# A change to a kernel

A Trainium2 kernel in raw Bass. Each change is traced through the code before it is run; then its result is given, and at the end why.

## The inputs

From the reference program:

~~~python
kernel_name = 'mk_flamingo_gated_d1_seqx_r8_3654a6'
~~~

The reference program's inputs, by name, type and shape:

~~~text
x: float32 [8, 128, 256]
ctx_2048: float32 [8, 128, 256]
g_xattn: float32 [1]
g_ffn: float32 [1]
L0_xattn_w: float32 [256]
L0_xattn_u: float32 [256]
L0_ffn_SU_ug: float32 [256]
L0_ffn_SU_dp: float32 [1024]
L0_ffn_Wscale_ug: float32 [2048]
L0_ffn_Wscale_dp: float32 [256]
L0_ffn_W_up: float32 [1024, 256]
L0_ffn_W_gate: float32 [1024, 256]
L0_ffn_W_down: float32 [256, 1024]
~~~

## The kernel

This version passes the check below. Parts that the changes do not touch are left out, as marked.

~~~python
from contextlib import ExitStack
import concourse.bass as bass
from concourse import mybir
F32 = mybir.dt.float32
F32R = mybir.dt.float32r
ALU = mybir.AluOpType
ACT = mybir.ActivationFunctionType
P = 128
NB = 8
C = 256
INTER = 1024
CT = C // P
JT = INTER // P
GB = 2
NG = NB // GB
GT = GB * P
GROUPS = ((0,), (1,), (2,), (3,))
LAST = len(GROUPS) - 1
SLOTS = len(GROUPS) * JT
EPS = 1e-5
C_MAX, C_MIN = 56.0, -50.0
M_NEG, M_POS = 0.45, 0.05
SCALE_DP = INTER ** -0.5
V_W, V_U, V_SUG, V_SDP, V_SUP, V_SGATE, V_WDP, V_GATE = 0, 2, 4, 6, 14, 22, 30, 32
NV = 34
WARM = GT
NBANKS = 4
LAG = 6
WHOLE = (0, 1)
HELD = (0, 1)
RING = 4
NM = JT // 2
PE_STAGES = {
    -1: [("warm", 9), ("keys", 0), ("warm", 2), ("w", 0), ("center", 0), ("warm", 2), ("w_rest", 0), ("x_part", 0), ("w", 1), ("w", 2), ("keys", 1),
        ("w_rest", 1), ("w", 3), ("warm", 2), ("y_part", 0), ("w_rest", 2), ("ones", 0), ("w_rest", 3), ("keys", 2)],
    1: [("keys", 3)],
    2: [("m", 0), ("m", 1)],
    3: [("m", 2)],
    4: [("fwht", 1), ("m", 3)],
    5: [("ones", 1)],
    11: [("fwht", 2)],
    12: [("ones", 2)],
    19: [("fwht", 3)],
    21: [("ones", 3)],
}
ACT_STAGES = {
    -1: [("setup", 0), ("own", 0), ("decay", 0), ("keys", 0), ("ratio", 0), ("signs", 0), ("w_hi", 0), ("center", 0), ("recip", 0), ("w_lo", 0), ("w_hi", 1),
        ("w_hi", 2), ("w_lo", 1), ("w_hi", 4), ("keys", 1), ("w_hi", 3), ("w_hi", 5), ("square", 0), ("rstd2", 0), ("norm1", 2), ("f_hi", 0),
        ("w_lo", 2), ("keys", 2), ("w_lo", 3), ("recip", 1), ("keys", 3)],
    0: [("m_hi", 0)],
    1: [("m_hi", 1), ("w_hi", 6)],
    2: [("m_hi", 2), ("w_hi", 7)],
    4: [("square", 1), ("m_hi", 3)],
    5: [("exp_block", (("recip", 2), ("rstd2", 1))), ("f_hi", 1)],
    9: [("x_hi", 2)],
    11: [("square", 2)],
    12: [("exp_block", (("recip", 3), ("rstd2", 2))), ("f_hi", 2)],
    17: [("x_hi", 3)],
    19: [("square", 3)],
    20: [("exp_block", (("rstd2", 3),))],
    21: [("f_hi", 3)],
}
DVE_STAGES = {
    -1: [("stats1", 0), ("setup_rows", 0), ("norm1", 0), ("setup_shift", 0), ("stats1", 1), ("scan_a", 0), ("mix_den", 0),
        ("av", 0), ("scan_av", 0), ("mix_num", 0), ("estimate", 0), ("newton", 0), ("stats1", 2), ("stats1", 3),
        ("scan_a", 1), ("root", 0), ("f_scaled", 0), ("mix_den", 1), ("f_lo", 0), ("av", 1), ("scan_av", 1), ("mix_num", 1),
        ("outs", 0), ("estimate", 1), ("newton", 1), ("x1", 1)],
    0: [("m_lo", 0)],
    1: [("m_lo", 1), ("scan_a", 2)],
    2: [("mix_den", 2), ("m_lo", 2)],
    3: [("scan_av", 2)],
    4: [("m_lo", 3), ("mix_num", 2)],
    5: [("root", 1), ("f_scaled", 1), ("f_lo", 1), ("scan_a", 3), ("estimate", 2)],
    7: [("newton", 2), ("x1", 2)],
    8: [("mix_den", 3), ("scan_av", 3), ("mix_num", 3), ("x_lo", 2)],
    12: [("root", 2), ("f_scaled", 2), ("f_lo", 2)],
    15: [("estimate", 3)],
    16: [("newton", 3), ("x1", 3), ("x_lo", 3)],
    20: [("root", 3), ("f_scaled", 3)],
    21: [("f_lo", 3)],
}
POOL_STAGES = {
    -1: [("rstd1", 0), ("rstd1", 1), ("norm1", 1), ("fly", 0), ("error", 0), ("fly", 1), ("fly", 2), ("rstd1", 2), ("fly", 3), ("rstd1", 3),
        ("fly", 4), ("norm1", 3), ("fly", 6), ("fly", 5), ("fly", 7), ("error", 1), ("w_lo", 4), ("w_lo", 5)],
    1: [("av", 2), ("w_lo", 6)],
    2: [("w_lo", 7), ("av", 3)],
    4: [("x1_first", 0)],
    6: [("error", 2)],
    9: [("sum", 2)],
    11: [("error", 3)],
    18: [("sum", 3)],
}
def stages(table):
    return [item for q in range(-1, SLOTS) for item in table.get(q, [])]
def places(table, name):
    return [g for n, g in stages(table) if n == name]
def group(q):
    return q // JT
def width(q):
    return GT * len(GROUPS[group(q)])
FILLS = []
# ... lines 102 to 105 left out
INDEX = {item: n for n, item in enumerate(FILLS)}
HALVES = [item for item in FILLS if item[0] in ("gate", "up")]
FILLED = {item: n + 1 for n, item in enumerate(HALVES)}
W_HI, M_HI = (places(ACT_STAGES, n) for n in ("w_hi", "m_hi"))
W_FULL, W_REST = (places(PE_STAGES, n) for n in ("w", "w_rest"))
X_HI = places(ACT_STAGES, "x_hi")
M_FULL = places(PE_STAGES, "m")
SHARED = ("norm1", "av", "error", "w_lo", "m_lo", "fly", "x_lo")
ON_DVE = {n: places(DVE_STAGES, n) for n in SHARED}
ON_POOL = {n: places(POOL_STAGES, n) for n in SHARED}
ON_ACT = {n: places(ACT_STAGES, n) for n in SHARED}
def build(nc, x, xt, ct, rows, consts, weights, w_down, out):
    with ExitStack() as stack:
        def sb(name, shape, dt=F32):
            return stack.enter_context(nc.sbuf_tensor(name, shape, dt))
        def bank(name):
            return stack.enter_context(nc.psum_tensor(name, [P, 512], F32))
        def sem(name):
            return stack.enter_context(nc.semaphore(name))
        X = sb("X", [P, NB, C])
        XT = sb("XT", [P, NG, CT, GT])
        V = sb("V", [P, NG, CT, GB, P])
        VR = sb("VR", [1, C])
        HI = sb("HI", [P, 3 * P + NV])
        STEP = sb("STEP", [P, GT])
        STEPR = sb("STEPR", [P, GT], F32R)
        WPLUS = sb("WPLUS", [P, C], F32R)
        TG = sb("TG", [P, 2])
        DEC, SUMU, CUR, RATIO, MPOS, NEGM, OUTS = (sb(n, [P, CT]) for n in ("DEC", "SUMU", "CUR", "RATIO", "MPOS", "NEGM", "OUTS"))
        NHALF = sb("NHALF", [P, GB])
        EPSC = sb("EPSC", [P, 1])
        ONES = sb("ONES", [P, P])
        MEAN, OWN = (sb(n, [P, P], F32R) for n in ("MEAN", "OWN"))
        GG = sb("GG", [P, CT, CT, P], F32R)
        AT = sb("AT", [P, CT, CT, P], F32R)
        D0 = sb("D0", [P, CT, GB, P])
        ALPHA = sb("ALPHA", [P, JT])
        WN = sb("WN", [P, 2, JT, C])
        WTH = sb("WTH", [P, 2, JT, CT, P], F32R)
        WTL = sb("WTL", [P, 2, JT, CT, P], F32R)
        DN = sb("DN", [P, JT, C])
        NI = sb("NI", [P, P], F32R)
        DB = sb("DB", [P, JT, C])
        MH = sb("MH", [P, JT, C], F32R)
        ML = sb("ML", [P, JT, C], F32R)
        BS1 = sb("BS1", [P, NB, 6])
        MV1 = sb("MV1", [P, NB, 2])
        VE1, RS1, NM1, NMR = (sb(n, [P, NB]) for n in ("VE1", "RS1", "NM1", "NMR"))
        EA = sb("EA", [P, NG - len(HELD), CT, GB, P])
        SQ = sb("SQ", [P, CT * GT + 1])
        SP_ = sb("SP_", [P, CT * GT + 1])
        YT = sb("YT", [P, CT, GT])
        DEN, R0 = (sb(n, [P, 2, CT, GB, P]) for n in ("DEN", "R0"))
        XH = sb("XH", [P, CT, GT], F32R)
        XL = sb("XL", [P, CT, GT], F32R)
        FSQ = sb("FSQ", [P, CT, GT])
        FSUM = sb("FSUM", [P, GT])
        RR, RB = (sb(n, [P, GT]) for n in ("RR", "RB"))
        FN = sb("FN", [P, CT, GT])
        FH = sb("FH", [P, NG, CT, GT], F32R)
        FL = sb("FL", [P, NG, CT, GT], F32R)
        S = sb("S", [P, RING * GT])
        H = sb("H", [P, RING * GT])
        HH = sb("HH", [P, JT, 2 * GT], F32R)
        HL = sb("HL", [P, JT, 2 * GT], F32R)
        UG = [bank(f"UG{i}") for i in range(NBANKS)]
        OD = bank("OD")
        KZ = bank("KZ")
        FX = bank("FX")
        VB = bank("VB")
        HAD, NEG, IDENT, VT = HI[:, 0:P], HI[:, P:2 * P], HI[:, 2 * P:3 * P], HI[:, 3 * P:3 * P + NV]
# ... lines 177 to 179 left out
        const_in, row_in, down_in, stored = (sem(n) for n in ("const_in", "row_in", "down_in", "stored"))
        w_in = {(m, h): sem(f"w{m}{h}_in") for m in range(2) for h in range(2)}
        steps_set, plus_clear, pads, d_clear, half, eps_set, ones_set, own_set = (sem(n) for n in (
            "steps_set", "plus_clear", "pads", "d_clear", "half", "eps_set", "ones_set", "own_set"))
        tanh_gate, decay_low, c_ready, m_ready, ratio_ready, decay_set, alpha, outs = (sem(n) for n in (
            "tanh_gate", "decay_low", "c_ready", "m_ready", "ratio_ready", "decay_set", "alpha", "outs"))
        signs, wplus, steps_r, centers, at_ready = (sem(n) for n in (
            "signs", "wplus", "steps_r", "centers", "at_ready"))
        filled, m_full, m_hi, w_full, w_hi, w_left, ni_ready = (sem(n) for n in (
            "filled", "m_full", "m_hi", "w_full", "w_hi", "w_left", "ni_ready"))
        by_dve, by_pool, by_act = ({n: sem(f"{n}_{e}") for n in SHARED} for e in ("dve", "pool", "act"))
        stats1, mv1, ve1, nm1, rstd1, shifted, k_turned, a_ready = (sem(n) for n in (
            "stats1", "mv1", "ve1", "nm1", "rstd1", "shifted", "k_turned", "a_ready"))
        scanned_a, scanned_v, den_ready, av_ready, num_ready = (sem(n) for n in ("scanned_a", "scanned_v", "den_ready", "av_ready", "num_ready"))
        ln_ready, r0_ready, y0_ready, y_ready = (sem(n) for n in ("ln_ready", "r0_ready", "y0_ready", "y_ready"))
        x1_first, x1_ready, x_hi, f_full, squared, summed, v_full, log_ready, rr_ready = (sem(n) for n in (
            "x1_first", "x1_ready", "x_hi", "f_full", "squared", "summed", "v_full", "log_ready", "rr_ready"))
        e_ready, f_scaled, f_hi, f_lo = (sem(n) for n in ("e_ready", "f_scaled", "f_hi", "f_lo"))
        silu_ready, h_ready, h_hi, h_lo, down_full, out_ready = (sem(n) for n in (
            "silu_ready", "h_ready", "h_hi", "h_lo", "down_full", "out_ready"))
        def arrival(g):
            return min(g, 2)
        def total(g, t):
            if g == LAST:
                return (OD, KZ)[(g + t) % 2][:, 0:GT * len(GROUPS[g])]
            return (OD, KZ)[g % 2][:, t * GT:(t + 1) * GT]
        def fill(item):
            if item[0] == "m":
                return (KZ, VB)[M_FULL.index(item[1]) % 2]
            return UG[INDEX[item] % NBANKS]
        def ring(tile, q):
            n, places = width(q), RING * GT // width(q)
            return tile[:, q % places * n:(q % places + 1) * n]
        def before(q):
            return q - RING
        def gate_part(q):
            return fill(("up", q))[:, 0:GT] if width(q) == GT else fill(("gate", q))[:, :]
        def up_part(q):
            return fill(("up", q))[:, GT:2 * GT] if width(q) == GT else fill(("up", q))[:, :]
        def wait_bank_free(eng, item):
            if item[0] == "m":
                k = M_FULL.index(item[1])
                if k == 0:
                    eng.wait_ge(a_ready, NG)
                elif k == 1:
                    eng.wait_ge(e_ready, 3)
                else:
                    wait_shared(eng, "m_lo", M_FULL[k - 2])
                return
            n = INDEX[item] - NBANKS
            if n >= 0:
# ... lines 231 to 237 left out
        def wait_shared(eng, name, *items):
            for on, done in ((ON_DVE, by_dve), (ON_POOL, by_pool), (ON_ACT, by_act)):
                counts = [on[name].index(n) + 1 for n in items if n in on[name]]
                if counts:
                    eng.wait_ge(done[name], max(counts))
        def w_part(tile, n):
            m, j = n % 2, 2 * (n // 2)
            return tile[:, m, j:j + 2, :, :].rearrange("p j t q -> p (j t q)")
        def n_part(n):
            return WN[:, n % 2, 2 * (n // 2):2 * (n // 2) + 2, :].rearrange("p j c -> p (j c)")
        def m_part(tile, a):
            return tile[:, 2 * a:2 * a + 2, :].rearrange("p j c -> p (j c)")
        def exps(g):
            if g in HELD:
                return OD[:, :].rearrange("p (t b q) -> p t b q", t=CT, b=GB)
            return EA[:, g - len(HELD), :, :, :]
        def values(g):
            if g in HELD:
                return OD[:, :].rearrange("p (t b q) -> p t b q", t=CT, b=GB)
            return V[:, g, :, :, :]
        def states(tile):
            return tile[:, 0:CT * GT].rearrange("p (t b q) -> p t b q", t=CT, b=GB)
        def lanes(tile):
            return tile.rearrange("p t b q -> p (t b) q")
        def normalise(eng, g, done):
            eng.wait_ge(rstd1, g + 1)
            for b in range(GB):
                n = GB * g + b
                i = eng.tensor_scalar(X[:, n, :], X[:, n, :], MV1[:, n, 0:1], RS1[:, n:n + 1], ALU.subtract, ALU.mult)
            i.then_inc(done, 1)
        def multiply_values(eng, g, done):
            eng.wait_ge(ctx_in[arrival(g)], 16)
            if g in HELD:
                eng.wait_ge(den_ready, g + 1)
            else:
                eng.wait_ge(a_ready, g + 1)
            eng.tensor_tensor(lanes(values(g)), lanes(exps(g)), lanes(V[:, g, :, :, :]), ALU.mult).then_inc(done, 1)
        def reciprocal_error(eng, g, done):
            eng.wait_ge(r0_ready, g + 1)
            eng.tensor_tensor(lanes(DEN[:, g % 2, :, :, :]), lanes(DEN[:, g % 2, :, :, :]), lanes(R0[:, g % 2, :, :, :]), ALU.mult).then_inc(done, 1)
        def split_weight(eng, n, done):
            eng.wait_ge(w_hi, W_HI.index(n) + 1)
            src = fill(("w", n))[:, :] if n in W_FULL else n_part(n)
            eng.tensor_tensor(w_part(WTL, n), src, w_part(WTH, n).bitcast(F32), ALU.subtract).then_inc(done, 1)
        def split_x1(eng, g, done):
            eng.wait_ge(x_hi, X_HI.index(g) + 1)
            if X_HI.index(g):
                eng.wait_ge(f_full, g)
            eng.tensor_tensor(XL[:, :, :], XT[:, g, :, :], XH[:, :, :].bitcast(F32), ALU.subtract).then_inc(done, 1)
        def fly(eng, n, done):
            level, h, sign = n // 4, n // 2 % 2, n % 2
            half = slice(h * JT // 2, (h + 1) * JT // 2)
            if level:
                wait_shared(eng, "fly", 2 * h, 2 * h + 1)
                s, d = (a[:, half, :].rearrange("p (two r) c -> p two (r c)", two=2) for a in (DB, DN))
                eng.tensor_tensor(d[:, sign, :], s[:, 0, :], s[:, 1, :], ALU.subtract if sign else ALU.add).then_inc(done, 1)
            else:
                eng.wait_ge(down_in, 16)
                s, d = (a[:, half, :].rearrange("p (i two) c -> p i two c", two=2) for a in (DN, DB))
                eng.tensor_tensor(d[:, :, sign, :], s[:, :, 0, :], s[:, :, 1, :], ALU.subtract if sign else ALU.add).then_inc(done, 1)
        block = stack.enter_context(nc.Block())
        @block.sync
        def _(sp):
            def load_x(i):
                b = slice(GB * i, GB * (i + 1) if i < 2 else NB)
                sp.dma_start(X[:, b, :], x[:, b, :]).then_inc(x_in[i], 16)
            def load_xt(i):
                g = slice(i, i + 1 if i < 2 else NG)
                sp.dma_start(XT[:, g, :, :], xt[:, g, :, :]).then_inc(xt_in[i], 16)
            def load_ctx(i):
                g = slice(i, i + 1 if i < 2 else NG)
                sp.dma_start(V[:, g, :, :, :], ct[:, g, :, :, :]).then_inc(ctx_in[i], 16)
            def load_w(m, h):
                j = slice(h * JT // 2, (h + 1) * JT // 2)
                sp.dma_start(WN[:, m, j, :], weights[:, m, j, :]).then_inc(w_in[m, h], 16)
            load_x(0)
            sp.dma_start(VR[:, :], rows).then_inc(row_in, 16)
            sp.dma_start(HI[:, :], consts).then_inc(const_in, 16)
            load_x(1)
            load_ctx(0)
            load_w(0, 0)
            load_xt(0)
            sp.dma_start(DN[:, :, :], w_down).then_inc(down_in, 16)
            load_w(1, 0)
            load_x(2)
            load_w(0, 1)
            load_w(1, 1)
            load_ctx(1)
            load_xt(1)
            load_ctx(2)
            load_xt(2)
            for g in range(LAST):
                sp.wait_ge(out_ready, CT * (g + 1))
                sp.dma_start(out[:, g, :, :], XT[:, g, :, :]).then_inc(stored, 16)
            for t in range(CT):
                sp.wait_ge(out_ready, CT * LAST + t + 1)
                sp.dma_start(out[:, GROUPS[LAST][0]:NG, t, :], XT[:, GROUPS[LAST][0]:NG, t, :]).then_inc(stored, 16)
            sp.wait_ge(stored, 16 * (LAST + CT))
        @block.gpsimd
        def _(pool):
            pool.memset(ONES[:, :], 1.0 / C).then_inc(ones_set, 1)
            pool.memset(WPLUS[:, :].bitcast(F32), 0.0).then_inc(plus_clear, 1)
            pool.iota(STEP[:, :].rearrange("p (b q) -> p b q", b=GB), [[0, GB], [-1, P]], 0, 0, allow_small_or_imprecise_dtypes=True).then_inc(steps_set, 1)
            pool.wait_ge(steps_set, 1)
            pool.tensor_copy(STEPR[:, :], STEP[:, :]).then_inc(steps_r, 1)
            pool.memset(D0[:, :, :, :], 0.0).then_inc(d_clear, 1)
            pool.memset(NHALF[:, :], -0.5).then_inc(half, 1)
            pool.memset(MEAN[:, :].bitcast(F32), -1.0 / C).then_inc(ones_set, 1)
            pool.memset(SQ[:, 0:1], 0.0).then_inc(pads, 1)
            pool.memset(SP_[:, 0:1], 0.0).then_inc(pads, 1)
            pool.memset(EPSC[:, :], EPS * C).then_inc(eps_set, 1)
            def stage(name, g):
                if name == "rstd1":
                    pool.wait_ge(half, 1)
                    pool.wait_ge(ve1, g + 1)
                    pool.tensor_tensor(RS1[:, GB * g:GB * (g + 1)], VE1[:, GB * g:GB * (g + 1)], NHALF[:, :], ALU.pow).then_inc(rstd1, 1)
                elif name == "fly":
                    fly(pool, g, by_pool["fly"])
                elif name == "x1_first":
                    pool.wait_ge(f_full, 1)
                    pool.tensor_tensor(XT[:, 0, :, :], XT[:, 0, :, :], YT[:, :, :], ALU.add).then_inc(x1_first, 1)
                elif name == "norm1":
                    normalise(pool, g, by_pool["norm1"])
                elif name == "w_lo":
                    split_weight(pool, g, by_pool["w_lo"])
                elif name == "av":
                    multiply_values(pool, g, by_pool["av"])
                elif name == "error":
                    reciprocal_error(pool, g, by_pool["error"])
                elif name == "x_lo":
                    split_x1(pool, g, by_pool["x_lo"])
                elif name == "sum":
                    pool.wait_ge(squared, CT + g)
                    if g > 2:
                        pool.wait_ge(v_full, g)
                    pool.tensor_tensor(FSUM[:, :], FSQ[:, 0, :], FSQ[:, 1, :], ALU.add).then_inc(summed, 1)
            for q in range(-1, SLOTS):
                if q >= 0:
                    n = width(q)
                    pool.wait_ge(h_hi, q + 1)
                    pool.tensor_tensor(HL[:, q % JT, 0:n], ring(H, q), HH[:, q % JT, 0:n].bitcast(F32), ALU.subtract).then_inc(h_lo, 1)
                for name, g in POOL_STAGES.get(q, []):
                    stage(name, g)
        @block.scalar
        def _(act):
            def stage(name, g):
# ... lines 384 to 397 left out
                elif name == "own":
                    act.wait_ge(const_in, 16)
                    act.activation(OWN[:, :], IDENT, ACT.Copy, bias=-1.0 / C).then_inc(own_set, 1)
                    act.activation(NI[:, :], IDENT, ACT.Copy, scale=-1.0).then_inc(ni_ready, 1)
                elif name == "signs":
                    act.wait_ge(const_in, 16)
                    for o in range(CT):
                        for t in range(CT):
                            act.activation(GG[:, o, t, :], NEG if o and t else HAD, ACT.Copy, scale=VT[:, V_SUG + t:V_SUG + t + 1]).then_inc(signs, 1)
                elif name == "center":
                    act.wait_ge(centers, 1)
                    act.activation(AT[:, :, :, :].rearrange("p o t q -> p t o q"), FX[:, :].rearrange("p (t o q) -> p t o q", t=CT, o=CT),
                                   ACT.Copy).then_inc(at_ready, 1)
                elif name == "norm1":
                    act.wait_ge(rstd1, g + 1)
                    act.wait_ge(nm1, g - 1)
                    for n in range(GB * g, GB * (g + 1)):
                        act.activation(NMR[:, n:n + 1], NM1[:, n:n + 1], ACT.Copy, scale=RS1[:, n:n + 1]).then_inc(shifted, 1)
                    for b in range(GB):
                        n = GB * g + b
                        act.wait_ge(shifted, GB * (g - 2) + b + 1)
                        i = act.activation(X[:, n, :], X[:, n, :], ACT.Identity, scale=RS1[:, n:n + 1], bias=NMR[:, n:n + 1])
                    i.then_inc(by_act["norm1"], 1)
                elif name == "keys":
                    act.wait_ge(k_turned, g + 1)
# ... lines 423 to 426 left out
                    for t in range(CT):
                        i = act.activation(exps(g)[:, t, :, :], KZ[:, t * GT:(t + 1) * GT].rearrange("p (b q) -> p b q", b=GB),
                                           ACT.Exp, bias=NEGM[:, t:t + 1])
                    i.then_inc(a_ready, 1)
                elif name == "recip":
                    act.wait_ge(den_ready, g + 1)
# ... lines 433 to 474 left out
                elif name == "rstd2":
                    act.wait_ge(v_full, g + 1)
                    if g == 0:
                        act.wait_ge(eps_set, 1)
                    act.activation(RR[:, :], VB[:, 0:GT], ACT.Ln, bias=EPSC[:, 0:1]).then_inc(log_ready, 1)
                    act.wait_ge(log_ready, g + 1)
                    if g:
                        act.wait_ge(e_ready, 3 * g)
                    act.activation(RR[:, :], RR[:, :], ACT.Exp, scale=-0.5).then_inc(rr_ready, 1)
                elif name == "f_hi":
                    for t in range(CT):
                        act.wait_ge(f_scaled, CT * g + t + 1)
                        act.activation(FH[:, g, t, :], FN[:, t, :], ACT.Copy).then_inc(f_hi, 1)
            def hi(q):
                n = width(q)
                act.wait_ge(h_ready, q + 1)
                act.activation(HH[:, q % JT, 0:n], ring(H, q), ACT.Copy).then_inc(h_hi, 1)
            def gate(q):
                j = q % JT
                if q == 0:
                    act.preload_act_table_set("silu_and_others")
                if before(q) >= 0:
                    act.wait_ge(h_ready, before(q) + 1)
                act.wait_ge(filled, FILLED["up" if width(q) == GT else "gate", q])
                act.activation(ring(S, q), gate_part(q), ACT.Silu, scale=VT[:, V_SGATE + j:V_SGATE + j + 1]).then_inc(silu_ready, 1)
                if q:
                    hi(q - 1)
# ... lines 502 to 508 left out
        def _(dve):
            def setup_rows():
                dve.wait_ge(row_in, 16)
                dve.wait_ge(plus_clear, 1)
                dve.tensor_scalar(WPLUS[0:1, :], VR[:, :], 0.0, None, ALU.max).then_inc(wplus, 1)
                dve.wait_ge(wplus, 1)
                dve.scalar_tensor_tensor(out=WPLUS[32:33, :], in0=VR[:, :], scalar=0.0, in1=WPLUS[0:1, :].bitcast(F32),
                                         op0=ALU.max, op1=ALU.subtract).then_inc(wplus, 1)
                dve.wait_ge(const_in, 16)
                dve.tensor_scalar(DEC[:, :], VT[:, V_W:V_W + CT], 0.0, None, ALU.min).then_inc(decay_low, 1)
            def setup_shift():
                dve.wait_ge(const_in, 16)
                dve.scalar_tensor_tensor(out=SUMU[:, :], in0=VT[:, V_W:V_W + CT], scalar=0.0, in1=VT[:, V_U:V_U + CT],
                                         op0=ALU.max, op1=ALU.add).then_inc(c_ready, 1)
                dve.wait_ge(c_ready, 1)
                dve.tensor_scalar(CUR[:, :], SUMU[:, :], C_MAX, C_MIN, ALU.min, ALU.max).then_inc(c_ready, 1)
                dve.wait_ge(c_ready, 2)
                dve.tensor_scalar(MPOS[:, :], CUR[:, :], 0.0, -M_POS, ALU.max, ALU.mult).then_inc(m_ready, 1)
                dve.wait_ge(m_ready, 1)
                dve.scalar_tensor_tensor(out=NEGM[:, :], in0=CUR[:, :], scalar=-M_NEG, in1=MPOS[:, :], op0=ALU.mult, op1=ALU.add).then_inc(m_ready, 1)
            def scan(tile, g, steps, done):
                dve.tensor_tensor_scan(tile[:, 1:CT * GT + 1], D0[:, :, :, :].rearrange("p t b q -> p (t b q)"), steps,
                                       0.0, ALU.mult, ALU.add).then_inc(done, 1)
                dve.wait_ge(done, 2 * g + 1)
                dve.memset(tile[:, P:CT * GT:P], 0.0).then_inc(done, 1)
            def stage(name, g):
# ... lines 535 to 538 left out
                elif name == "outs":
                    dve.wait_ge(const_in, 16)
                    dve.scalar_tensor_tensor(out=ALPHA[:, :], in0=VT[:, V_SUP:V_SUP + JT], scalar=SCALE_DP, in1=VT[:, V_SDP:V_SDP + JT],
                                             op0=ALU.mult, op1=ALU.mult).then_inc(alpha, 1)
                    dve.wait_ge(const_in, 16)
                    dve.wait_ge(tanh_gate, 2)
                    dve.tensor_scalar(OUTS[:, :], VT[:, V_WDP:V_WDP + CT], TG[:, 1:2], None, ALU.mult).then_inc(outs, 1)
                elif name == "stats1":
                    dve.wait_ge(x_in[arrival(g)], 16)
                    part = slice(GB * g, GB * (g + 1))
                    for n in range(GB * g, GB * (g + 1)):
                        dve.bn_stats(BS1[:, n, :], X[:, n, :]).then_inc(stats1, 1)
                    dve.wait_ge(stats1, (g + 1) * GB)
                    for n in range(GB * g, GB * (g + 1)):
                        i = dve.bn_aggr(MV1[:, n, :], BS1[:, n, :])
                    i.then_inc(mv1, 1)
                    dve.wait_ge(mv1, g + 1)
                    dve.tensor_scalar(VE1[:, part], MV1[:, part, 1], EPS, None, ALU.add).then_inc(ve1, 1)
                    if g in ON_ACT["norm1"]:
                        dve.tensor_scalar(NM1[:, part], MV1[:, part, 0], -1.0, None, ALU.mult).then_inc(nm1, 1)
                elif name == "norm1":
                    normalise(dve, g, by_dve["norm1"])
                elif name == "av":
                    multiply_values(dve, g, by_dve["av"])
                elif name == "scan_a":
                    dve.wait_ge(decay_set, CT)
                    dve.wait_ge(pads, 2)
                    if g:
                        dve.wait_ge(den_ready, g)
                    dve.wait_ge(a_ready, g + 1)
                    scan(SQ, g, OD[:, :] if g in HELD else EA[:, g - len(HELD), :, :, :].rearrange("p t b q -> p (t b q)"), scanned_a)
                elif name == "scan_av":
# ... lines 571 to 608 left out
                elif name == "x1":
# ... lines 610 to 612 left out
                    xg = XT[:, g, :, :].rearrange("p t (b q) -> p (t b) q", q=P)
                    dve.scalar_tensor_tensor(out=xg, in0=lanes(values(g)), scalar=TG[:, 0:1], in1=xg, op0=ALU.mult, op1=ALU.add).then_inc(x1_ready, 1)
                elif name == "x_lo":
                    split_x1(dve, g, by_dve["x_lo"])
                elif name == "root":
                    var = VB[:, 0:GT]
                    dve.wait_ge(rr_ready, g + 1)
                    dve.scalar_tensor_tensor(out=var, in0=var, scalar=EPS * C, in1=RR[:, :], op0=ALU.add, op1=ALU.mult).then_inc(e_ready, 1)
                    dve.wait_ge(e_ready, 3 * g + 1)
                    dve.tensor_tensor(var, var, RR[:, :], ALU.mult).then_inc(e_ready, 1)
                    dve.wait_ge(e_ready, 3 * g + 2)
                    dve.scalar_tensor_tensor(out=RB[:, :], in0=var, scalar=3.0, in1=RR[:, :], op0=ALU.subtract, op1=ALU.mult).then_inc(e_ready, 1)
                elif name == "f_scaled":
                    dve.wait_ge(e_ready, 3 * g + 3)
                    if g:
                        dve.wait_ge(f_hi, CT * g)
                        dve.wait_ge(f_lo, g)
                    for t in range(CT):
                        dve.scalar_tensor_tensor(out=FN[:, t, :], in0=FX[:, t * GT:(t + 1) * GT], scalar=-0.5, in1=RB[:, :],
                                                 op0=ALU.mult, op1=ALU.mult).then_inc(f_scaled, 1)
                elif name == "f_lo":
                    dve.wait_ge(f_hi, CT * (g + 1))
                    dve.tensor_tensor(FL[:, g, :, :], FN[:, :, :], FH[:, g, :, :].bitcast(F32), ALU.subtract).then_inc(f_lo, 1)
                elif name == "fly":
                    fly(dve, g, by_dve["fly"])
                elif name == "w_lo":
                    split_weight(dve, g, by_dve["w_lo"])
                elif name == "m_lo":
                    dve.wait_ge(m_hi, M_HI.index(g) + 1)
                    dve.tensor_tensor(m_part(ML, g), fill(("m", g))[:, :], m_part(MH, g).bitcast(F32), ALU.subtract).then_inc(by_dve["m_lo"], 1)
            def out_of(g, t):
                xg = XT[:, GROUPS[g][0]:GROUPS[g][-1] + 1, t, :]
                dve.wait_ge(down_full, g + 1 if g < LAST else LAST + 1 + t)
                if g == 0:
                    dve.wait_ge(x1_first, 1)
                dve.scalar_tensor_tensor(out=xg, in0=total(g, t).rearrange("p (g n) -> p g n", n=GT), scalar=OUTS[:, t:t + 1], in1=xg,
                                         op0=ALU.mult, op1=ALU.add).then_inc(out_ready, 1)
            def hidden(q):
                j, n = q % JT, width(q)
                dve.wait_ge(silu_ready, q + 1)
                if n > GT:
                    dve.wait_ge(filled, FILLED["up", q])
                if q == 0:
                    dve.wait_ge(alpha, 1)
                    dve.wait_ge(outs, 1)
                if before(q) >= 0:
                    dve.wait_ge(h_lo, before(q) + 1)
                dve.scalar_tensor_tensor(out=ring(H, q), in0=ring(S, q), scalar=ALPHA[:, j:j + 1], in1=up_part(q),
                                         op0=ALU.mult, op1=ALU.mult).then_inc(h_ready, 1)
            for q in range(-1, SLOTS):
                if q >= 0:
# ... lines 664 to 671 left out
        @block.tensor
        def _(pe):
            def stage(name, g):
                if name == "warm":
                    pe.wait_ge(ones_set, 1)
                    for _ in range(g):
                        pe.matmul(VB[:, 0:WARM].rearrange("p (k q) -> p k q", q=P), ONES[:, :], ONES[:, :].unsqueeze(1).broadcast_to([P, WARM // P, P]),
                                  start=True, stop=True)
                elif name == "keys":
                    if g == 0:
                        pe.wait_ge(const_in, 16)
                    else:
                        pe.wait_ge(a_ready, g)
                    wait_shared(pe, "norm1", g)
                    for t in range(CT):
                        for b in range(GB):
                            pe.matmul(KZ[:, t * GT + b * P:t * GT + (b + 1) * P], X[:, GB * g + b, t * P:(t + 1) * P], IDENT, is_transpose=True,
# ... lines 689 to 695 left out
                elif name == "center":
                    pe.wait_ge(signs, CT * CT)
                    pe.wait_ge(own_set, 1)
                    pe.wait_ge(ones_set, 2)
# ... lines 700 to 726 left out
                elif name == "w":
                    item, m, j = ("w", g), g % 2, 2 * (g // 2)
                    wait_bank_free(pe, item)
                    pe.wait_ge(const_in, 16)
                    pe.wait_ge(w_in[m, j // NM], 16)
# ... lines 732 to 735 left out
                elif name == "w_rest":
                    pe.wait_ge(w_hi, W_HI.index(g) + 1)
                    pe.wait_ge(ni_ready, 1)
                    pe.matmul(fill(("w", g))[:, :], NI[:, :], w_part(WTH, g), start=False, stop=True, skip_group_check=True).then_inc(w_left, 1)
                elif name == "fwht":
                    pe.wait_ge(f_scaled, CT * g)
                    if g in WHOLE:
                        pe.wait_ge(x1_ready, g)
                        for t in range(CT):
                            for o in range(CT):
                                i = pe.matmul(FX[:, o * GT:(o + 1) * GT], AT[:, o, t, :].bitcast(F32), XT[:, g, t, :],
                                              start=(o == t == 0), stop=(t == CT - 1), skip_group_check=True)
                    else:
                        pe.wait_ge(x_hi, X_HI.index(g) + 1)
                        for n, part in enumerate((XH, XL)):
                            if n:
                                wait_shared(pe, "x_lo", g)
                            for o in range(CT):
                                for t in range(CT):
# ... lines 755 to 757 left out
                elif name == "ones":
                    if g == 1:
                        pe.wait_ge(squared, CT + 1)
                        wait_shared(pe, "m_lo", *M_FULL[1::2])
                        for t in range(CT):
                            i = pe.matmul(VB[:, 0:GT], ONES[:, :], FSQ[:, t, :], start=(t == 0), stop=(t == CT - 1))
                    elif g:
                        pe.wait_ge(e_ready, 3 * g)
                        pe.wait_ge(summed, g - 1)
                        i = pe.matmul(VB[:, 0:GT], ONES[:, :], FSUM[:, :], start=True, stop=True)
# ... lines 768 to 784 left out
                def product(m, w, f, t, start, stop):
                    dst = gate_part(q) if m == 0 else up_part(q)
                    return pe.matmul(dst.rearrange("p (g n) -> p g n", n=GT), w[:, m, j, t, :], f[:, chunks, t, :],
                                     start=start, stop=stop, skip_group_check=True)
# ... lines 789 to 817 left out
            def down_part(q, t):
                g, j = divmod(q, JT)
                n = width(q)
                for k, (m, h) in enumerate(((MH, HH), (ML, HH), (MH, HL))):
                    a = pe.matmul(total(g, t), m[:, j, t * P:(t + 1) * P], h[:, j, 0:n],
                                  start=(j == 0 and k == 0 and (t == 0 or g == LAST)), stop=(j == JT - 1 and k == 2), skip_group_check=True)
                if j == JT - 1 and (t == CT - 1 or g == LAST):
                    a.then_inc(down_full, 1)
            def down(q):
                g, j = divmod(q, JT)
                pe.wait_ge(h_lo, q + 1)
                if q < JT and j % 2 == 0:
                    wait_shared(pe, "m_lo", j // 2)
                for t in range(CT):
                    if j == 0 and (t == 0 or g == LAST):
                        user = g - 2 + t
                        if user >= 0:
                            pe.wait_ge(out_ready, CT * (user + 1))
                        elif user == -1:
                            wait_shared(pe, "m_lo", *M_FULL[0::2])
                        else:
                            pe.wait_ge(x1_ready, len(HELD) - 1)
                    down_part(q, t)
            for q in range(-1, SLOTS):
                if q >= 0:
                    up(q)
                if q >= LAG:
                    down(q - LAG)
                for name, g in PE_STAGES.get(q, []):
                    stage(name, g)
            for q in range(SLOTS - LAG, SLOTS):
                pe.wait_ge(h_lo, q + 1)
                down_part(q, 0)
            for q in range(SLOTS - LAG, SLOTS):
                down_part(q, 1)
def hadamard(n):
    import numpy as np
    h = np.ones((1, 1), np.float32)
    while h.shape[0] < n:
        h = np.block([[h, h], [h, -h]])
    return h
def kernel(**inputs):
# ... lines 860 to 862 left out
    def turned(a):
        return np.ascontiguousarray(np.asarray(a).reshape(NG, GB, P, CT, P).transpose(4, 0, 3, 1, 2).reshape(P, NG, CT, GT))
# ... lines 865 to 881 left out
    args = [nc.dram_tensor(n, a.shape, F32, kind="ExternalInput").ap() for n, a in arrays.items()]
    out = nc.dram_tensor("out_0", (P, NG, CT, GT), F32, kind="ExternalOutput").ap()
# ... lines 884 to 887 left out
~~~

## The check

Each version is built for the chip and then run in the instruction-level simulator with its race detector on. The run must end, and the outputs must be finite and agree with the reference within bounds. A version can fail by a data race, a semaphore race, a deadlock, NaN or inf, wrong values, a read of memory that it has not written, or a refusal by the build. The simulator fills memory that was never written with NaN and refuses most reads of bytes that still belong to an earlier tile. The race detector takes semaphore waits and drains, with what follows from them, as order. Queue order serves between TensorE's matmuls and transposes, except in the row-tile case below; on another engine it does not order a compute instruction's write after an earlier compute instruction's read, whatever the distance. It also counts as data races, when nothing orders them, two engines on one PSUM bank and 32-partition quadrant, reads included; two matmuls from different row tiles of one tiling mode into one bank and quadrant; and two Pool instructions in which different Q7 cores both read or both write the same 16 partitions, the cores being counted from each operand's start partition. A wait on an engine's compute instruction covers its earlier compute instructions. Most reads of SBUF or PSUM bytes last written under another tensor's name are refused, padding included.

## Change 1, to the kernel above

~~~diff
--- before.py
+++ after.py
@@ -26,68 +26,75 @@
 WARM = GT
 NBANKS = 4
 LAG = 6
+TAIL = 3
 WHOLE = (0, 1)
 HELD = (0, 1)
 RING = 4
 NM = JT // 2
 PE_STAGES = {
-    -1: [("warm", 9), ("keys", 0), ("warm", 2), ("w", 0), ("center", 0), ("warm", 2), ("w_rest", 0), ("x_part", 0), ("w", 1), ("w", 2), ("keys", 1),
-        ("w_rest", 1), ("w", 3), ("warm", 2), ("y_part", 0), ("w_rest", 2), ("ones", 0), ("w_rest", 3), ("keys", 2)],
-    1: [("keys", 3)],
-    2: [("m", 0), ("m", 1)],
-    3: [("m", 2)],
-    4: [("fwht", 1), ("m", 3)],
-    5: [("ones", 1)],
+    -1: [("warm", 9), ("keys", 0), ("warm", 5), ("center", 0), ("w", 0), ("warm", 2), ("x_part", 0), ("w_rest", 0), ("w", 1), ("w", 2),
+        ("w_rest", 1), ("w", 3), ("y_part", 0), ("keys", 1), ("w_rest", 2), ("ones", 0), ("w_rest", 3), ("warm", 10)],
+    0: [("keys", 2)],
+    1: [("m", 0)],
+    2: [("m", 1)],
+    3: [("fwht", 1), ("m", 2)],
+    4: [("keys", 3), ("ones", 1)],
+    5: [("m", 3)],
     11: [("fwht", 2)],
     12: [("ones", 2)],
     19: [("fwht", 3)],
     21: [("ones", 3)],
 }
 ACT_STAGES = {
-    -1: [("setup", 0), ("own", 0), ("decay", 0), ("keys", 0), ("ratio", 0), ("signs", 0), ("w_hi", 0), ("center", 0), ("recip", 0), ("w_lo", 0), ("w_hi", 1),
-        ("w_hi", 2), ("w_lo", 1), ("w_hi", 4), ("keys", 1), ("w_hi", 3), ("w_hi", 5), ("square", 0), ("rstd2", 0), ("norm1", 2), ("f_hi", 0),
-        ("w_lo", 2), ("keys", 2), ("w_lo", 3), ("recip", 1), ("keys", 3)],
-    0: [("m_hi", 0)],
-    1: [("m_hi", 1), ("w_hi", 6)],
-    2: [("m_hi", 2), ("w_hi", 7)],
-    4: [("square", 1), ("m_hi", 3)],
-    5: [("exp_block", (("recip", 2), ("rstd2", 1))), ("f_hi", 1)],
+    -1: [("setup", 0), ("own", 0), ("decay", 0), ("keys", 0), ("ratio", 0), ("signs", 0), ("center", 0), ("recip", 0), ("w_hi", 0), ("w_lo", 0), ("w_hi", 1),
+        ("w_hi", 2), ("w_lo", 1), ("w_hi", 3), ("w_hi", 4), ("ve1", 2), ("square", 0), ("ve1", 3), ("keys", 1), ("rstd2", 0), ("norm1", 2), ("f_hi", 0),
+        ("w_lo", 2), ("recip", 1), ("w_lo", 3), ("w_hi", 5), ("keys", 2)],
+    1: [("m_hi", 0), ("w_hi", 6)],
+    2: [("m_hi", 1), ("w_hi", 7)],
+    3: [("square", 1), ("m_hi", 2)],
+    4: [("exp_block", (("rstd2", 1), ("keys", 3))), ("f_hi", 1)],
+    5: [("m_hi", 3)],
+    8: [("exp_block", (("recip", 2), ("recip", 3)))],
     9: [("x_hi", 2)],
     11: [("square", 2)],
-    12: [("exp_block", (("recip", 3), ("rstd2", 2))), ("f_hi", 2)],
+    13: [("exp_block", (("rstd2", 2),)), ("f_hi", 2)],
     17: [("x_hi", 3)],
     19: [("square", 3)],
     20: [("exp_block", (("rstd2", 3),))],
     21: [("f_hi", 3)],
 }
 DVE_STAGES = {
-    -1: [("stats1", 0), ("setup_rows", 0), ("norm1", 0), ("setup_shift", 0), ("stats1", 1), ("scan_a", 0), ("mix_den", 0),
+    -1: [("stats1", 0), ("setup_rows", 0), ("norm1", 0), ("setup_shift", 0), ("stats1", 1), ("outs", 0), ("scan_a", 0), ("mix_den", 0),
         ("av", 0), ("scan_av", 0), ("mix_num", 0), ("estimate", 0), ("newton", 0), ("stats1", 2), ("stats1", 3),
         ("scan_a", 1), ("root", 0), ("f_scaled", 0), ("mix_den", 1), ("f_lo", 0), ("av", 1), ("scan_av", 1), ("mix_num", 1),
-        ("outs", 0), ("estimate", 1), ("newton", 1), ("x1", 1)],
-    0: [("m_lo", 0)],
-    1: [("m_lo", 1), ("scan_a", 2)],
-    2: [("mix_den", 2), ("m_lo", 2)],
-    3: [("scan_av", 2)],
-    4: [("m_lo", 3), ("mix_num", 2)],
-    5: [("root", 1), ("f_scaled", 1), ("f_lo", 1), ("scan_a", 3), ("estimate", 2)],
-    7: [("newton", 2), ("x1", 2)],
-    8: [("mix_den", 3), ("scan_av", 3), ("mix_num", 3), ("x_lo", 2)],
-    12: [("root", 2), ("f_scaled", 2), ("f_lo", 2)],
-    15: [("estimate", 3)],
-    16: [("newton", 3), ("x1", 3), ("x_lo", 3)],
+        ("estimate", 1), ("newton", 1), ("x1", 1)],
+    0: [("scan_a", 2), ("mix_den", 2)],
+    1: [("m_lo", 0)],
+    2: [("m_lo", 1)],
+    3: [("m_lo", 2), ("scan_av", 2)],
+    4: [("root", 1), ("f_scaled", 1), ("f_lo", 1)],
+    5: [("m_lo", 3), ("mix_num", 2)],
+    6: [("scan_a", 3), ("mix_den", 3)],
+    7: [("scan_av", 3)],
+    8: [("estimate", 2), ("mix_num", 3)],
+    9: [("newton", 2), ("x1", 2), ("x_lo", 2)],
+    10: [("estimate", 3)],
+    11: [("newton", 3), ("x1", 3)],
+    13: [("root", 2), ("f_scaled", 2), ("f_lo", 2)],
+    17: [("x_lo", 3)],
     20: [("root", 3), ("f_scaled", 3)],
     21: [("f_lo", 3)],
 }
 POOL_STAGES = {
-    -1: [("rstd1", 0), ("rstd1", 1), ("norm1", 1), ("fly", 0), ("error", 0), ("fly", 1), ("fly", 2), ("rstd1", 2), ("fly", 3), ("rstd1", 3),
-        ("fly", 4), ("norm1", 3), ("fly", 6), ("fly", 5), ("fly", 7), ("error", 1), ("w_lo", 4), ("w_lo", 5)],
-    1: [("av", 2), ("w_lo", 6)],
-    2: [("w_lo", 7), ("av", 3)],
-    4: [("x1_first", 0)],
-    6: [("error", 2)],
-    9: [("sum", 2)],
-    11: [("error", 3)],
+    -1: [("rstd1", 0), ("rstd1", 1), ("fly", 0), ("fly", 1), ("error", 0), ("norm1", 1), ("fly", 2), ("rstd1", 2), ("fly", 3), ("rstd1", 3),
+        ("fly", 4), ("fly", 6), ("fly", 5), ("fly", 7), ("w_lo", 4), ("error", 1), ("w_lo", 5), ("av", 2), ("norm1", 3)],
+    1: [("w_lo", 6)],
+    2: [("w_lo", 7)],
+    4: [("av", 3)],
+    5: [("x1_first", 0)],
+    8: [("error", 2)],
+    9: [("error", 3)],
+    11: [("sum", 2)],
     18: [("sum", 3)],
 }
 def stages(table):
@@ -161,7 +168,6 @@
         FSQ = sb("FSQ", [P, CT, GT])
         FSUM = sb("FSUM", [P, GT])
         RR, RB = (sb(n, [P, GT]) for n in ("RR", "RB"))
-        FN = sb("FN", [P, CT, GT])
         FH = sb("FH", [P, NG, CT, GT], F32R)
         FL = sb("FL", [P, NG, CT, GT], F32R)
         S = sb("S", [P, RING * GT])
@@ -201,11 +207,11 @@
             return min(g, 2)
         def total(g, t):
             if g == LAST:
-                return (OD, KZ)[(g + t) % 2][:, 0:GT * len(GROUPS[g])]
+                return (FX, VB)[t][:, 0:GT * len(GROUPS[g])]
             return (OD, KZ)[g % 2][:, t * GT:(t + 1) * GT]
         def fill(item):
             if item[0] == "m":
-                return (KZ, VB)[M_FULL.index(item[1]) % 2]
+                return (KZ, VB, OD, OD)[M_FULL.index(item[1])]
             return UG[INDEX[item] % NBANKS]
         def ring(tile, q):
             n, places = width(q), RING * GT // width(q)
@@ -220,11 +226,13 @@
             if item[0] == "m":
                 k = M_FULL.index(item[1])
                 if k == 0:
-                    eng.wait_ge(a_ready, NG)
+                    eng.wait_ge(a_ready, 3)
                 elif k == 1:
                     eng.wait_ge(e_ready, 3)
+                elif k == 2:
+                    eng.wait_ge(x1_ready, 1)
                 else:
-                    wait_shared(eng, "m_lo", M_FULL[k - 2])
+                    wait_shared(eng, "m_lo", M_FULL[2])
                 return
             n = INDEX[item] - NBANKS
             if n >= 0:
@@ -315,9 +323,9 @@
             sp.dma_start(HI[:, :], consts).then_inc(const_in, 16)
             load_x(1)
             load_ctx(0)
+            sp.dma_start(DN[:, :, :], w_down).then_inc(down_in, 16)
             load_w(0, 0)
             load_xt(0)
-            sp.dma_start(DN[:, :, :], w_down).then_inc(down_in, 16)
             load_w(1, 0)
             load_x(2)
             load_w(0, 1)
@@ -408,14 +416,20 @@
                     act.wait_ge(centers, 1)
                     act.activation(AT[:, :, :, :].rearrange("p o t q -> p t o q"), FX[:, :].rearrange("p (t o q) -> p t o q", t=CT, o=CT),
                                    ACT.Copy).then_inc(at_ready, 1)
+                elif name == "ve1":
+                    act.wait_ge(mv1, g + 1)
+                    part = slice(GB * g, GB * (g + 1))
+                    act.activation(VE1[:, part], MV1[:, part, 1], ACT.Copy, bias=EPS).then_inc(ve1, 1)
+                    if g in ON_ACT["norm1"]:
+                        act.activation(NM1[:, part], MV1[:, part, 0], ACT.Copy, scale=-1.0).then_inc(nm1, 1)
                 elif name == "norm1":
                     act.wait_ge(rstd1, g + 1)
-                    act.wait_ge(nm1, g - 1)
+                    act.wait_ge(nm1, ON_ACT["norm1"].index(g) + 1)
                     for n in range(GB * g, GB * (g + 1)):
                         act.activation(NMR[:, n:n + 1], NM1[:, n:n + 1], ACT.Copy, scale=RS1[:, n:n + 1]).then_inc(shifted, 1)
                     for b in range(GB):
                         n = GB * g + b
-                        act.wait_ge(shifted, GB * (g - 2) + b + 1)
+                        act.wait_ge(shifted, GB * ON_ACT["norm1"].index(g) + b + 1)
                         i = act.activation(X[:, n, :], X[:, n, :], ACT.Identity, scale=RS1[:, n:n + 1], bias=NMR[:, n:n + 1])
                     i.then_inc(by_act["norm1"], 1)
                 elif name == "keys":
@@ -484,7 +498,7 @@
                 elif name == "f_hi":
                     for t in range(CT):
                         act.wait_ge(f_scaled, CT * g + t + 1)
-                        act.activation(FH[:, g, t, :], FN[:, t, :], ACT.Copy).then_inc(f_hi, 1)
+                        act.activation(FH[:, g, t, :], FX[:, t * GT:(t + 1) * GT], ACT.Copy).then_inc(f_hi, 1)
             def hi(q):
                 n = width(q)
                 act.wait_ge(h_ready, q + 1)
@@ -552,10 +566,9 @@
                     for n in range(GB * g, GB * (g + 1)):
                         i = dve.bn_aggr(MV1[:, n, :], BS1[:, n, :])
                     i.then_inc(mv1, 1)
-                    dve.wait_ge(mv1, g + 1)
-                    dve.tensor_scalar(VE1[:, part], MV1[:, part, 1], EPS, None, ALU.add).then_inc(ve1, 1)
-                    if g in ON_ACT["norm1"]:
-                        dve.tensor_scalar(NM1[:, part], MV1[:, part, 0], -1.0, None, ALU.mult).then_inc(nm1, 1)
+                    if g < 2:
+                        dve.wait_ge(mv1, g + 1)
+                        dve.tensor_scalar(VE1[:, part], MV1[:, part, 1], EPS, None, ALU.add).then_inc(ve1, 1)
                 elif name == "norm1":
                     normalise(dve, g, by_dve["norm1"])
                 elif name == "av":
@@ -624,15 +637,12 @@
                     dve.scalar_tensor_tensor(out=RB[:, :], in0=var, scalar=3.0, in1=RR[:, :], op0=ALU.subtract, op1=ALU.mult).then_inc(e_ready, 1)
                 elif name == "f_scaled":
                     dve.wait_ge(e_ready, 3 * g + 3)
-                    if g:
-                        dve.wait_ge(f_hi, CT * g)
-                        dve.wait_ge(f_lo, g)
-                    for t in range(CT):
-                        dve.scalar_tensor_tensor(out=FN[:, t, :], in0=FX[:, t * GT:(t + 1) * GT], scalar=-0.5, in1=RB[:, :],
+                    for t in range(CT):
+                        dve.scalar_tensor_tensor(out=FX[:, t * GT:(t + 1) * GT], in0=FX[:, t * GT:(t + 1) * GT], scalar=-0.5, in1=RB[:, :],
                                                  op0=ALU.mult, op1=ALU.mult).then_inc(f_scaled, 1)
                 elif name == "f_lo":
                     dve.wait_ge(f_hi, CT * (g + 1))
-                    dve.tensor_tensor(FL[:, g, :, :], FN[:, :, :], FH[:, g, :, :].bitcast(F32), ALU.subtract).then_inc(f_lo, 1)
+                    dve.tensor_tensor(FL[:, g, :, :], FX[:, :].rearrange("p (t n) -> p t n", t=CT), FH[:, g, :, :].bitcast(F32), ALU.subtract).then_inc(f_lo, 1)
                 elif name == "fly":
                     fly(dve, g, by_dve["fly"])
                 elif name == "w_lo":
@@ -682,6 +692,8 @@
                         pe.wait_ge(const_in, 16)
                     else:
                         pe.wait_ge(a_ready, g)
+                    if g == 3:
+                        wait_shared(pe, "m_lo", M_FULL[0])
                     wait_shared(pe, "norm1", g)
                     for t in range(CT):
                         for b in range(GB):
@@ -738,7 +750,7 @@
                     pe.wait_ge(ni_ready, 1)
                     pe.matmul(fill(("w", g))[:, :], NI[:, :], w_part(WTH, g), start=False, stop=True, skip_group_check=True).then_inc(w_left, 1)
                 elif name == "fwht":
-                    pe.wait_ge(f_scaled, CT * g)
+                    pe.wait_ge(f_lo, g)
                     if g in WHOLE:
                         pe.wait_ge(x1_ready, g)
                         for t in range(CT):
@@ -758,7 +770,7 @@
                 elif name == "ones":
                     if g == 1:
                         pe.wait_ge(squared, CT + 1)
-                        wait_shared(pe, "m_lo", *M_FULL[1::2])
+                        wait_shared(pe, "m_lo", M_FULL[1])
                         for t in range(CT):
                             i = pe.matmul(VB[:, 0:GT], ONES[:, :], FSQ[:, t, :], start=(t == 0), stop=(t == CT - 1))
                     elif g:
@@ -830,13 +842,18 @@
                     wait_shared(pe, "m_lo", j // 2)
                 for t in range(CT):
                     if j == 0 and (t == 0 or g == LAST):
-                        user = g - 2 + t
-                        if user >= 0:
+                        user = g - 2
+                        if g == LAST:
+                            if t == 0:
+                                pe.wait_ge(f_lo, NG)
+                            else:
+                                pe.wait_ge(e_ready, 3 * NG)
+                        elif user >= 0:
                             pe.wait_ge(out_ready, CT * (user + 1))
                         elif user == -1:
-                            wait_shared(pe, "m_lo", *M_FULL[0::2])
+                            pe.wait_ge(a_ready, NG)
                         else:
-                            pe.wait_ge(x1_ready, len(HELD) - 1)
+                            wait_shared(pe, "m_lo", *M_FULL[2:])
                     down_part(q, t)
             for q in range(-1, SLOTS):
                 if q >= 0:
@@ -845,10 +862,14 @@
                     down(q - LAG)
                 for name, g in PE_STAGES.get(q, []):
                     stage(name, g)
-            for q in range(SLOTS - LAG, SLOTS):
+            for q in range(SLOTS - LAG, SLOTS - 1):
                 pe.wait_ge(h_lo, q + 1)
                 down_part(q, 0)
-            for q in range(SLOTS - LAG, SLOTS):
+            for q in range(SLOTS - LAG, SLOTS - LAG + TAIL):
+                down_part(q, 1)
+            pe.wait_ge(h_lo, SLOTS)
+            down_part(SLOTS - 1, 0)
+            for q in range(SLOTS - LAG + TAIL, SLOTS):
                 down_part(q, 1)
 def hadamard(n):
     import numpy as np
~~~

### Trace

1. The diff, in order.
- `TAIL = 3`: splits the closing down loops.
- The four stage tables: "keys", "m", "w" and "center" are reordered; `ve1` on ACT is new; keys 3 moves into an exp block at q=4; recip 2 and 3 share a block at q=8.
- `FN` is dropped; f is scaled in place in bank FX.
- `total(LAST, t)` becomes (FX, VB)[t]; `fill(("m", a))` becomes (KZ, VB, OD, OD).
- `wait_bank_free` for m: a_ready 3, e_ready 3, x1_ready 1, m_lo of M_FULL[2].
- The w_down load moves earlier.
- `ve1` for groups 2 and 3 and `nm1` for group 2 move to ACT; norm1 indexes `ON_ACT`.
- `f_hi`, `f_scaled`, `f_lo` use FX; fwht waits on `f_lo`.
- keys 3 waits on m_lo of M_FULL[0]; ones 1 waits on m_lo of M_FULL[1].
- `down` bank waits and the tail order change.

2. Counts that depend on stage order. keys run 0,1,2,3 on PE and on ACT. W_HI is 0,1,2,3,4,5,6,7; its waits use `W_HI.index`. Is every item still issued once? w_lo: ACT 0,1,2,3; Pool 4,5,6,7. m_lo: DVE 0..3. av: DVE 0,1; Pool 2,3. error: Pool 0..3. recip: 0, 1, 2, 3. newton, estimate and x1 stay in group order. norm1: DVE 0, Pool 1 and 3, ACT 2. None is lost.

3. `ve1`. DVE increments it for g=0,1 and ACT for 2,3. Could an ACT increment stand in for a DVE one? ACT waits `mv1 >= 3`. DVE issues VE1(0) and VE1(1) before bn_aggr(2), whose increment makes mv1 3. The wait on a later DVE instruction covers earlier ones, so ve1 is at 2 when ACT adds its first. Pool waits 1,2,3,4 in order. For ve1(3) ACT follows its own ve1(2), and `ve1 >= 4` needs both. `nm1` has one increment, for g=2, and `ON_ACT["norm1"]` is [2], index 0: wait 1. shifted: waits 1 and 2, as the old formula gives. Copy with a float bias already occurs in `own`. Closed.

4. Pool order in the prologue: rstd1 0, rstd1 1, fly 0, fly 1, error 0, norm1 1, fly 2, rstd1 2. rstd1 2 needs ACT ve1(2), which follows w_hi 4 and earlier. Does ACT up to there need Pool beyond error 0? w_hi 0..4 need PE's w 0..3, with w 4 a weight read from WN (w_hi 4 is not in W_FULL, so a plain copy). PE before those: keys 0, center, x_part 0, w_rest 0, w 1, w 2, w_rest 1, w 3. x_part and w 1 need nothing of Pool beyond its opening writes (STEPR and WPLUS among them) and rstd1 0 as far as shown. ACT center waits PE centers, which waits signs, issued by ACT earlier. No cycle is visible. The next ACT stages are square 0 (needs PE y_part), ve1 3, keys 1 (PE keys 1 after y_part 0, norm1 1 on Pool). y_part presumably needs newton 0, which needs error 0, ahead of norm1 1 on Pool. rstd2 0 needs ones 0, which needs square 0. DVE newton 0 precedes stats1 2 and 3, which produce mv1 3 and 4. ve1 2 on ACT precedes square 0 and needs stats1 2, which comes after DVE newton 0: fine, since newton 0 needs only recip 0 and error 0, both before.

5. PE "w" banks: w g uses UG[INDEX % 4]; the bank waits are partly left out. w_rest 2 waits w_hi 3 (index 2), w_rest 3 waits 4. ACT issues w_hi 2 and 3 ahead of keys 1. PE order: w 2, w_rest 1, w 3, y_part 0, keys 1, w_rest 2. Is ACT's w_hi 3 before ve1 2 dependent on w 3? Yes, and w 3 precedes y_part. ACT w_lo 1 waits for w_hi and possibly w_left 2 (left out); w_rest 1 is ahead of w 3. Fine.

6. HELD groups 0 and 1 use OD: keys 1 on ACT writes exps(1) into OD. The guard is in omitted lines 423–426. When is OD free of values(0)? y0 of group 0 is read by newton 0; the omitted guard's semaphore is unchanged, though ACT keys 1 now comes after ve1 3, later than before. No new hazard follows.

7. exps(2): a_ready 3 arrives at ACT keys 2, last in the prologue; PE keys 2 moves to q=0, after up(0). ACT's last prologue stage waits k_turned 3 while ACT gate(0) lies behind it. PE up(0) needs wait_bank_free for its banks, and f_hi, f_lo and weights of slot 0. Can up(0) wait on ACT work behind keys 2? FILLS 0..n starts with w 0..3 in UG banks 0..3, so slot 0 waits on w_lo 0 or later of the same banks. ACT w_lo 0..3 and f_hi 0 precede keys 2. up(0) itself uses weights w_lo 0, 1. keys 2 waits a_ready 2 and norm1 2, both earlier on ACT. So PE reaches keys 2. Slots up to q=0 only. Closed.

8. Pool in the prologue now ends with av 2, then norm1 3. av 2 waits a_ready 3, thus PE keys 2 at q=0 and ACT keys 2. Before that: w_lo 4 (w_hi 5), error 1 (r0_ready 2 from ACT recip 1), w_lo 5 (w_hi 6th, ACT before keys 2). None needs Pool later. norm1 3 is before the q=0 HL. up(0), keys 2 do not need h_lo. DVE q=0: hidden 0, then scan_a 2, mix_den 2, waits a_ready 3. Does any DVE item before that need Pool norm1 3? No. But av 2 writes `V[:, 2]` from EA without waiting on DVE; scan_a 2 only reads EA. Fine. x1 1 sits at the end of DVE's prologue, after newton 1, which waits error 1. Fine.

9. m stages. m 0 at q=1 writes KZ: `a_ready 3` means ACT has read keys 2 out of KZ. m 1 writes VB: e_ready 3 means root 0's last read of VB is done. m 2 at q=3 writes OD: x1_ready 1. Which x1 increments x1_ready? DVE x1 runs for g=1 first; it reads values(1) in OD. Are there later readers of OD for group 1? Old code used `x1_ready, len(HELD) - 1` = 1 for OD as well, and x1 1 is the last in the chain. m 3 into OD waits m_lo 2. Then group 0's down at q=6 waits m_lo of items 2 and 3 on OD: DVE m_lo 3 runs at q=5, m_hi 3 (ACT, q=5) read earlier than m_lo 3 by its own wait. PE m 3 is at q=5. Group 0's down of j=6 uses MH part 3, covered.

10. keys 3 at q=4 waits a_ready 3, m_lo 0, norm1 3: KZ read by m_hi 0 and m_lo 0 is finished. ACT at q=4 runs the block rstd2 1, then keys 3; rstd2 1 waits v_full 2 from ones 1, next after keys 3 on PE at q=4. ones 1 waits squared 3+… from ACT square 1 at q=3, and m_lo 1. m_hi 1 precedes m_lo 1. PE fwht 1 at q=3 waits `f_lo 1` and x1_ready 1, and writes FX. Then f_scaled 1 on DVE waits e_ready 6, and squares read FX earlier: FX written in place after `rr_ready 2`, behind square 1 on ACT order with completion, since squared is waited on by PE ones, v_full, then rstd2. Closed by that chain.

11. In-place FX: f_hi reads on ACT after f_scaled CT*g+t+1. DVE's f_scaled t=1 may write columns 256–511 of FX while ACT f_hi t=0 reads columns 0–255 of the same bank. DVE issues both without waiting between: `for t in range(CT): dve.scalar_tensor_tensor(out=FX[...]...).then_inc(f_scaled, 1)`. ACT waits only `f_scaled >= CT*g + 1` for t=0. FX is one [P, 512] F32 tensor, 2 KiB, a single bank, all quadrants. So DVE's second instruction and ACT's first access have no order. Could some other wait order them? ACT's waits in f_hi are on f_scaled alone; rstd2 precedes f_scaled. Nothing DVE does before t=1 waits on f_hi. The Trainium skill's PSUM page states that ScalarE and VectorE on one bank and quadrant at once collide, disjoint columns included. In the old code ACT read FN in SBUF, so this did not arise. The check counts it as a data race.

12. Does this happen in the first group? f_scaled 0 on DVE, f_hi 0 on ACT: f_hi 0 waits f_scaled ≥ 1 then reads FX[:, 0:256]; DVE's t=1 read and write of FX[:, 256:512] follows directly. Unordered on every run.

13. Remaining places. `total(LAST)` in FX waits f_lo 4 and VB waits e_ready 12; in slots q ≥ 24 both come from q=20–21 stages. The tail loops: h_lo SLOTS is waited before the last FX and VB pieces, and VB pieces for q = 26..28 have h_lo covered by the first loop. These hold.

14. Forecast: the bank FX is met by ACT and DVE together in f_hi 0 against f_scaled 0, with no order, which the race detector counts as a data race. No earlier build refusal or deadlock was found on the printed lines.

Verdict before the run: it fails with a data race (chance of passing: 6 in 100).

### Result

The version failed with a data race.

~~~text
PsumBankConflict: PSUM bank conflict (core 0): Activation READ(VB) and the earlier PE WRITE(VB) both use PSUM bank 7, partitions 0-31, and nothing orders them: the earlier instruction is PE instruction #71 and engine Activation is only synchronized with PE instructions through #61.
Prior Instruction I-984 :  PE Matmult out=[dt.float32@VB_set:[[512, 128], [1, 256]]] in=[dt.float32@ONES_set:[[128, 128], [0, 2], [1, 128]], dt.float32@ONES_set:[[128, 128], [1, 128]]] start_tensor_calc=True stop_tensor_calc=True tile_size=(128, 128) tile_position=(0, 0) 
Current Instruction I-278 : ACT Activation wait:S[eps_set]>=1 out=[dt.float32@RR_set:[[256, 128], [1, 256]]] in=[dt.float32@VB_set:[[512, 128], [1, 256]], dt.float32@EPSC_set:[[1, 128], [1, 1]], 1, 0] func=ActivationFunctionType.Ln  update:S[log_ready]++1
~~~

## Trying a fix

ACT's `Ln` in `rstd2` 0 reads VB while PE #71, a `warm` matmul, has written it; ACT is ordered with PE only through #61. The new `("warm", 10)` follows `("ones", 0)`, so its ten matmuls, #62 to #71 if the counting is consecutive, come after the sum that `v_full` reports. They also overwrite that sum. A repair must keep the warming off VB. KZ serves: `keys` 1 is its last use, `a_ready` 2 ends ACT's reads, and `keys` 2 needs that count anyway. Waiting on VB for `e_ready` 3 would hold the warming until `root` 0 is done. Step 11's FX fault is real too: `f_hi` starts at the first `f_scaled` increment while DVE still works in that bank. It must wait for both.

~~~diff
--- before.py
+++ after.py
@@ -34,5 +34,5 @@
 PE_STAGES = {
     -1: [("warm", 9), ("keys", 0), ("warm", 5), ("center", 0), ("w", 0), ("warm", 2), ("x_part", 0), ("w_rest", 0), ("w", 1), ("w", 2),
-        ("w_rest", 1), ("w", 3), ("y_part", 0), ("keys", 1), ("w_rest", 2), ("ones", 0), ("w_rest", 3), ("warm", 10)],
+        ("w_rest", 1), ("w", 3), ("y_part", 0), ("keys", 1), ("w_rest", 2), ("ones", 0), ("w_rest", 3), ("warm_keys", 10)],
     0: [("keys", 2)],
     1: [("m", 0)],
@@ -498,5 +498,5 @@
                 elif name == "f_hi":
                     for t in range(CT):
-                        act.wait_ge(f_scaled, CT * g + t + 1)
+                        act.wait_ge(f_scaled, CT * (g + 1))
                         act.activation(FH[:, g, t, :], FX[:, t * GT:(t + 1) * GT], ACT.Copy).then_inc(f_hi, 1)
             def hi(q):
@@ -683,8 +683,11 @@
         def _(pe):
             def stage(name, g):
-                if name == "warm":
+                if name in ("warm", "warm_keys"):
                     pe.wait_ge(ones_set, 1)
+                    if name == "warm_keys":
+                        pe.wait_ge(a_ready, 2)
+                    idle = KZ if name == "warm_keys" else VB
                     for _ in range(g):
-                        pe.matmul(VB[:, 0:WARM].rearrange("p (k q) -> p k q", q=P), ONES[:, :], ONES[:, :].unsqueeze(1).broadcast_to([P, WARM // P, P]),
+                        pe.matmul(idle[:, 0:WARM].rearrange("p (k q) -> p k q", q=P), ONES[:, :], ONES[:, :].unsqueeze(1).broadcast_to([P, WARM // P, P]),
                                   start=True, stop=True)
                 elif name == "keys":
~~~

VB now keeps the sum of `ones` 0 until `root` 0 has used it, and the ten warm matmuls touch KZ only after ACT has read `keys` 1. ACT reaches `keys` 1 before `rstd2` 0, so the new PE wait closes no visible cycle. With both `f_scaled` increments awaited, FX passes whole from DVE to ACT and back. The main risk is another fault in the many moved stages, whose waits are partly left out. Chance of passing: 77 in 100.

The patched version passed the check.

The passing run shows VB cured and no other race. It is not proof that FX needed its hunk, which no run tested alone, and the patched version was not run on a chip. "#62 to #71" skips `w_rest` 3, which follows `ones` 0. "A repair must keep the warming off VB" is too strong: the wait for `e_ready` 3 named after it would also order the matmuls behind the last use of the sum. "It must wait for both" is too strong as well: scaling into SBUF, as before, would also do. The patch gives up the overlap of `f_hi` with the second `f_scaled` and holds the warming for `keys` 1.

## Why change 1 failed

The deciding rule, that two engines on one PSUM bank and quadrant need an order, is in the check's terms and on the Trainium skill's PSUM page. In the passing kernel every `warm` stood before `ones` 0, and PE's next write of VB, `m` 1, waited `e_ready` 3. `w_rest` 3 waits for a `w_hi` that ACT issues before `rstd2`, so it did not hold the new matmuls back. A chip can be harmed too: colliding reads mostly return wrong data, and a warm matmul that lands before the read has already replaced the sum.

The trace in hindsight. It reached the outcome by a wrong cause: steps 11 and 12 rested on FX, while the run stopped at VB, between PE and ACT.

Step 1 lists "keys", "m", "w" and "center" as reordered and omits the `("warm", 10)` placed after `ones` 0. No later step follows who writes VB between `ones` 0 and `root` 0.

Step 14 forecasts the wrong pair, ACT and DVE in `f_hi` 0. The run stopped in `rstd2` 0, which comes before `f_hi` 0 on ACT.

The FX conflict of step 11 follows from the printed code, but no run reported it; the patched version removes it by making `f_hi` wait for both `f_scaled` increments. Steps 4, 5 and 6 leaned partly on left-out waits.

To carry over. When dummy matmuls are moved or added in a TensorE stage list, check what their output bank holds at that point and whether a wait covers its last reader on every other engine.
